# The R-side block write to DRAM on the Activation queue and its ordering with the lane load that follows

A Trainium2 kernel in raw Bass, reviewed for correctness before it was run.

## The reference

~~~python
import numpy as np
import jax
import jax.numpy as jnp
def _softmax(x, axis=-1):
    return jax.nn.softmax(x, axis=axis)
def _gelu(x):
    return jax.nn.gelu(x, approximate=True)
def _silu(x):
    return jax.nn.silu(x)
def _sigmoid(x):
    return jax.nn.sigmoid(x)
def _layernorm(x, axis=-1, eps=1e-05):
    m = jnp.mean(x, axis=axis, keepdims=True)
    v = jnp.var(x, axis=axis, keepdims=True)
    return (x - m) / jnp.sqrt(v + eps)
def _scatter_add(tgt, idx, src, axis=0):
    return tgt.at[idx].add(src)
def _segment_sum(src, seg, n):
    return jax.ops.segment_sum(src, seg, n)
kernel_name = 'mk_prb_d1_jaxref_r8_8d8976'
def setup_inputs(seed: int=0):
    np.random.seed(seed)
    _w = jnp.asarray
    def _L0_attn_setup():
        import jax, jax.numpy as jnp
        import numpy as np
        B, T, DM, H, DH = (4, 256, 128, 16, 64)
        DI = H * DH
        CLIP = 1.0
        LN_EPS = 1e-05
        key = jax.random.key(seed)
        ks = jax.random.split(key, 9)
        def xav(k, shape):
            lim = float(np.sqrt(6.0 / (shape[0] + shape[1])))
            return jax.random.uniform(k, shape, jnp.float32, -lim, lim)
        def kai(k, shape):
            lim = float(1.0 / np.sqrt(shape[1]))
            return jax.random.uniform(k, shape, jnp.float32, -lim, lim)
        return {'x': jax.random.normal(ks[0], (B, T, DM), jnp.float32), 'Wq': xav(ks[1], (DI, DM)), 'Wk': xav(ks[2], (DI, DM)), 'Wv': xav(ks[3], (DI, DM)), 'Wa': kai(ks[4], (DI, DM)), 'ba': jnp.full((DI,), 3.0, jnp.float32), 'Wb': kai(ks[5], (H, DM)), 'bb': jnp.zeros((H,), jnp.float32), 'Wg': kai(ks[6], (H, DM)), 'bg': jnp.zeros((H,), jnp.float32), 'WaR': kai(ks[7], (DI, DM)), 'baR': jnp.full((DI,), 3.0, jnp.float32), 'Wo': xav(ks[8], (DM, DI)), 'ln_w': jnp.ones((DM,), jnp.float32), 'ln_b': jnp.zeros((DM,), jnp.float32)}
    _L0_attn_in = _L0_attn_setup()
    def _L0_ffn_setup():
        import jax, jax.numpy as jnp
        import numpy as np
        D_IN, D_HID = (128, 512)
        def _ternary(key, shape):
            return jax.random.randint(key, shape, -1, 2).astype(jnp.float32)
        def _tlin(x, w, s):
            return jnp.einsum('bsi,oi->bso', x, w) * s
        key = jax.random.key(seed)
        ks = jax.random.split(key, 12)
        inv = lambda fan: 1.0 / np.sqrt(fan).astype(np.float32)
        return {'x': jax.random.normal(ks[0], (4, 256, D_IN), dtype=jnp.float32), 'w1_w': _ternary(ks[1], (D_HID, D_IN)), 'w1_s': jax.random.uniform(ks[2], (D_HID,), dtype=jnp.float32) * inv(D_IN), 'w2_w': _ternary(ks[3], (D_HID, D_IN)), 'w2_s': jax.random.uniform(ks[4], (D_HID,), dtype=jnp.float32) * inv(D_IN), 'h1_w': _ternary(ks[5], (D_HID, D_HID)), 'h1_s': jax.random.uniform(ks[6], (D_HID,), dtype=jnp.float32) * inv(D_HID), 'h2_w': _ternary(ks[7], (D_HID, D_HID)), 'h2_s': jax.random.uniform(ks[8], (D_HID,), dtype=jnp.float32) * inv(D_HID), 'w3_w': _ternary(ks[9], (D_IN, D_HID)), 'w3_s': jax.random.uniform(ks[10], (D_IN,), dtype=jnp.float32) * inv(D_HID)}
    _L0_ffn_in = _L0_ffn_setup()
    _d = {'L0_attn_x': _L0_attn_in['x'], 'L0_attn_Wq': _L0_attn_in['Wq'], 'L0_attn_Wk': _L0_attn_in['Wk'], 'L0_attn_Wv': _L0_attn_in['Wv'], 'L0_attn_Wa': _L0_attn_in['Wa'], 'L0_attn_ba': _L0_attn_in['ba'], 'L0_attn_Wb': _L0_attn_in['Wb'], 'L0_attn_bb': _L0_attn_in['bb'], 'L0_attn_Wg': _L0_attn_in['Wg'], 'L0_attn_bg': _L0_attn_in['bg'], 'L0_attn_WaR': _L0_attn_in['WaR'], 'L0_attn_baR': _L0_attn_in['baR'], 'L0_attn_Wo': _L0_attn_in['Wo'], 'L0_attn_ln_w': _L0_attn_in['ln_w'], 'L0_attn_ln_b': _L0_attn_in['ln_b'], 'L0_ffn_w1_w': _L0_ffn_in['w1_w'], 'L0_ffn_w1_s': _L0_ffn_in['w1_s'], 'L0_ffn_w2_w': _L0_ffn_in['w2_w'], 'L0_ffn_w2_s': _L0_ffn_in['w2_s'], 'L0_ffn_h1_w': _L0_ffn_in['h1_w'], 'L0_ffn_h1_s': _L0_ffn_in['h1_s'], 'L0_ffn_h2_w': _L0_ffn_in['h2_w'], 'L0_ffn_h2_s': _L0_ffn_in['h2_s'], 'L0_ffn_w3_w': _L0_ffn_in['w3_w'], 'L0_ffn_w3_s': _L0_ffn_in['w3_s']}
    _x0 = _d['L0_attn_x']
    _d['L0_attn_x'] = jax.random.normal(jax.random.fold_in(jax.random.key(seed), 1), (16, 256, 128), dtype=_x0.dtype)
    del _x0
    return _d
def reference(L0_attn_x, L0_attn_Wq, L0_attn_Wk, L0_attn_Wv, L0_attn_Wa, L0_attn_ba, L0_attn_Wb, L0_attn_bb, L0_attn_Wg, L0_attn_bg, L0_attn_WaR, L0_attn_baR, L0_attn_Wo, L0_attn_ln_w, L0_attn_ln_b, L0_ffn_w1_w, L0_ffn_w1_s, L0_ffn_w2_w, L0_ffn_w2_s, L0_ffn_h1_w, L0_ffn_h1_s, L0_ffn_h2_w, L0_ffn_h2_s, L0_ffn_w3_w, L0_ffn_w3_s):
    def _L0_attn_ref(x, Wq, Wk, Wv, Wa, ba, Wb, bb, Wg, bg, WaR, baR, Wo, ln_w, ln_b):
        import jax, jax.numpy as jnp
        import numpy as np
        B, T, DM, H, DH = (4, 256, 128, 16, 64)
        DI = H * DH
        CLIP = 1.0
        LN_EPS = 1e-05
        Bs, Ts, _ = x.shape
        residual = x
        mu = jnp.mean(x, -1, keepdims=True)
        var = jnp.mean((x - mu) ** 2, -1, keepdims=True)
        xn = (x - mu) / jnp.sqrt(var + LN_EPS) * ln_w + ln_b
        q = (xn @ Wq.T).reshape(Bs, Ts, H, DH)
        k = (xn @ Wk.T).reshape(Bs, Ts, H, DH)
        v = (xn @ Wv.T).reshape(Bs, Ts, H, DH)
        alpha = jax.nn.sigmoid(xn @ Wa.T + ba).reshape(Bs, Ts, H, DH)
        aR = jax.nn.sigmoid(xn @ WaR.T + baR).reshape(Bs, Ts, H, DH)
        beta = jax.nn.sigmoid(xn @ Wb.T + bb)
        gamma = jax.nn.sigmoid(xn @ Wg.T + bg)
        tm = lambda a: jnp.moveaxis(a, 1, 0)
        xs = (tm(q), tm(k), tm(v), tm(alpha), tm(aR), tm(beta), tm(gamma))
        S0 = jnp.zeros((Bs, H, DH, DH), x.dtype)
        def step(carry, inp):
            S, R = carry
            q_t, k_t, v_t, a_t, aR_t, b_t, g_t = inp
            kn = k_t / jnp.maximum(jnp.linalg.norm(k_t, axis=-1, keepdims=True), 1e-12)
            pred = jnp.einsum('bhji,bhj->bhi', S, kn)
            r = jnp.clip(v_t - pred, -CLIP, CLIP)
            S = a_t[..., None] * S
            kp = jnp.einsum('bhd,bhde->bhe', kn, S)
            S = S + b_t[..., None, None] * kn[..., None] * (v_t - kp)[..., None, :]
            o = jnp.einsum('bhji,bhj->bhi', S, q_t)
            R = aR_t[..., None] * R
            kpR = jnp.einsum('bhd,bhde->bhe', kn, R)
            R = R + g_t[..., None, None] * kn[..., None] * (r - kpR)[..., None, :]
            o = o + jnp.einsum('bhji,bhj->bhi', R, q_t)
            return ((S, R), o)
        _, os = jax.lax.scan(step, (S0, S0), xs)
        out = jnp.moveaxis(os, 0, 1).reshape(Bs, Ts, DI) @ Wo.T
        return out + residual
    def _L0_ffn_ref(x, w1_w, w1_s, w2_w, w2_s, h1_w, h1_s, h2_w, h2_s, w3_w, w3_s):
        import jax, jax.numpy as jnp
        import numpy as np
        D_IN, D_HID = (128, 512)
        def _ternary(key, shape):
            return jax.random.randint(key, shape, -1, 2).astype(jnp.float32)
        def _tlin(x, w, s):
            return jnp.einsum('bsi,oi->bso', x, w) * s
        h = jax.nn.silu(_tlin(x, w1_w, w1_s)) * _tlin(x, w2_w, w2_s)
        h = jax.nn.gelu(_tlin(h, h1_w, h1_s), approximate=False)
        h = jax.nn.gelu(_tlin(h, h2_w, h2_s), approximate=False)
        return _tlin(h, w3_w, w3_s)
    x = L0_attn_x
    xn = _layernorm(x, axis=-1)
    x = x + _L0_attn_ref(xn, L0_attn_Wq, L0_attn_Wk, L0_attn_Wv, L0_attn_Wa, L0_attn_ba, L0_attn_Wb, L0_attn_bb, L0_attn_Wg, L0_attn_bg, L0_attn_WaR, L0_attn_baR, L0_attn_Wo, L0_attn_ln_w, L0_attn_ln_b) + _L0_ffn_ref(xn, L0_ffn_w1_w, L0_ffn_w1_s, L0_ffn_w2_w, L0_ffn_w2_s, L0_ffn_h1_w, L0_ffn_h1_s, L0_ffn_h2_w, L0_ffn_h2_s, L0_ffn_w3_w, L0_ffn_w3_s)
    return x
_drawn_inputs = setup_inputs
def setup_inputs(seed=0):
    import zlib
    import numpy as np
    out = dict(_drawn_inputs(seed))
    spreads = {'L0_attn_ba': (3.0, 0.2),
     'L0_attn_bb': (0.0, 0.1),
     'L0_attn_bg': (0.0, 0.1),
     'L0_attn_baR': (3.0, 0.2),
     'L0_attn_ln_w': (1.0, 0.2),
     'L0_attn_ln_b': (0.0, 0.1)}
    factors = {}
    for name, (base, spread) in spreads.items():
        noise = np.random.default_rng([zlib.crc32(name.encode()), seed]).standard_normal(out[name].shape)
        drawn = base * np.exp(spread * noise) if base else spread * noise
        out[name] = jnp.asarray(drawn.astype(out[name].dtype))
    for name, factor in factors.items():
        out[name] = (out[name] * factor).astype(out[name].dtype)
    return out
~~~

## The kernel before

This version failed with a semaphore race:

~~~text
SemaphoreRace: Activation (I-55971) increments semaphore 174:n_out_r from 4032 to 4048 and is not ordered after SP (I-2014)'s wait for it >= 4032, which can be met by Activation (I-55927) (incremented it to 3984), Activation (I-55928) (incremented it to 4000), Activation (I-55929) (incremented it to 4016), Activation (I-55930) (incremented it to 4032) and also by Activation (I-55928) (incremented it to 4000), Activation (I-55929) (incremented it to 4016), Activation (I-55930) (incremented it to 4032) and this update: on hardware the wait may pass after either.
~~~

Parts that the change does not touch are left out, as marked.

~~~python
import math
from contextlib import ExitStack
import numpy as np
import concourse.bass as bass
from concourse import mybir
F32 = mybir.dt.float32
I32 = mybir.dt.int32
ALU = mybir.AluOpType
ACT = mybir.ActivationFunctionType
AX = mybir.AxisListType
P = 128
B, T, DM = 16, 256, 128
H, DH = 16, 64
DI = H * DH
HID = 512
NBLK = B * T // P
QD = H // 4
NQ = B * QD
LAST = NQ - 1
C = 64
NCH = T // C
SUB = 32
MID = SUB // 2 - 1
BASE = 16
NM = 2 * NCH * 2
RING = 4
EPS = 1e-5
NORM_MIN2 = 1e-24
NORM_SHIFT = 20
EXP_MAX = 180.0
FFN_TOK = 512
GROUPS = B * T // FFN_TOK
LANE_STEPS = 2 * (BASE - 1) + 1
OPS = 6
WCOLS = 5 * 256
KF_S, QF_S, KP_S, KF_R, QF_R = range(5)
M_ID, M_BD, M_TRI, M_Z0, M_Z1 = 0, 128, 256, 448, 480
NCONST = 512
SEMAPHORES = {
# ... lines 40 to 63 left out
    "pr_ps": "products in PSUM (6 a quad)", "pr_sb": "masked in SBUF (6 a quad)",
    "n_out": "N's diagonal blocks of S in DRAM (4 DMAs a quad)", "n_out_r": "R's (4 DMAs)", "n_in": "one block a lane (2 DMAs)",
    "lane_step": "GpSimd's steps of the substitution (LANE_STEPS a quad)",
    "x_out": "inverses of 16 in DRAM (2 DMAs)", "x_in": "on their blocks (4 DMAs)", "zt": "turned",
# ... lines 68 to 88 left out
def delta_rule_layer(nc, x, win, woT, wbg_in, bbg_in, nb_in, lnw, lnb,
                     w1T, w2T, h1T, h2T, w3T, s1, s2, sh1, sh2, s3, consts, out):
    ctx = ExitStack()
    with ctx:
        def sb(name, cols, dt=F32, rows=P):
            return ctx.enter_context(nc.sbuf_tensor(name, [rows, cols], dt))
        bank = [ctx.enter_context(nc.psum_tensor(f"bank{i}", [P, 512], F32)) for i in range(8)]
        s = {name: ctx.enter_context(nc.semaphore(name)) for name in SEMAPHORES}
# ... lines 97 to 109 left out
        with ExitStack() as pa:
            def sa(name, cols):
                return pa.enter_context(nc.sbuf_tensor(name, [P, cols], F32))
# ... lines 113 to 130 left out
        with ExitStack() as pb:
            def sbb(name, cols, rows=P):
                return pb.enter_context(nc.sbuf_tensor(name, [rows, cols], F32))
# ... lines 134 to 155 left out
            KQF = ring("KQF", RING, 5 * 2 * (T - C))
# ... lines 157 to 159 left out
            AS = ring("AS", 3, NCH * 2 * 3 * C)
            AR = ring("AR", 3, NCH * 2 * 2 * C)
# ... lines 162 to 165 left out
            XF = sbb("XF", NM * C)
# ... lines 167 to 179 left out
        n_dram = nc.dram_tensor("n_dram", (2, 4, NM, SUB, SUB), F32).ap()
        x_dram = nc.dram_tensor("x_dram", (2, 4, NM, SUB, SUB), F32).ap()
        beta_dram = nc.dram_tensor("beta_dram", (2 * H, B * T), F32).ap()
        acc_dram = nc.dram_tensor("acc_dram", (P, B * T), F32).ap()
# ... lines 184 to 202 left out
        def _(sp):
# ... lines 204 to 254 left out
            def blocks_out(n):
                need(sp, "pr_sb", OPS * n + NCH)
                need(sp, "n_in", (n - 1) * 2 * 16)
                for e in range(4):
                    quad, cols = slice(e * SUB, (e + 1) * SUB), slice(e % 2 * SUB, (e % 2 + 1) * SUB)
                    src = AS[n % 3][quad, :].rearrange("p (m k t) -> p m k t", m=2 * NCH, t=C)[:, :, 0, cols]
                    sp.dma_start(n_dram[n % 2, e, 0:2 * NCH].rearrange("m s t -> s m t"), src).then_inc(s["n_out"], 16)
            def lanes_in(n):
# ... lines 263 to 266 left out
                for j in range(2):
                    blk = slice(j * BASE, (j + 1) * BASE)
                    sp.dma_start(v3(lane_n[j * half_lanes:(j + 1) * half_lanes, :], BASE),
                                 n_dram[n % 2].rearrange("e m s t -> (e m) s t")[:, blk, blk]).then_inc(s["n_in"], 16)
            def load_acc(b):
                need(sp, "acc_out", 16)
# ... lines 273 to 856 left out
                if e:
                    add_out(k - 1)
                if d:
                    s_right(k, 2)
                if l:
                    turn_inverse(k + 1)
                if d:
                    r_state(k, 1)
                if a:
                    scale_k(k + 3)
                if d:
                    s_state(k, 2)
                if a:
                    own_half(k + 3)
                if d:
                    s_clip(k, 2)
                    r_right(k, 2)
                if a:
                    operands_k(k + 3)
                if l:
                    level0(k + 1)
                    turn_level0(k + 1)
                if d:
                    s_right(k, 3)
                if a:
                    operands_q(k + 3)
                if d:
                    r_state(k, 2)
                if a:
                    operands_prev(k + 3)
                if d:
                    s_clip(k, 3)
                    r_right(k, 3)
                if l:
                    level1(k + 1)
            for k in range(-3, LAST + 2):
                body(k)
        @block.gpsimd
        def _(pool):
            def far(n):
                need(pool, "cum", 2 * n + 2)
                need(pool, "e_k", n)
                cm = v3(cum[:, :], NM)
                anchor = cm[:, :, SUB + MID:SUB + MID + 1]
                pool.tensor_tensor(v3(dk[:, 4 * T:6 * T], NM), cm[:, :, 0:SUB], anchor.to_broadcast([P, NM, SUB]), ALU.subtract)
                pool.tensor_tensor(v3(dk[:, 6 * T:], NM), anchor, cm[:, :, C - 1:C], ALU.subtract).then_inc(s["dfar"], 1)
            def against_state(n):
                r = n % RING
                need(pool, "e_full", n + 1)
                need(pool, "kn", n + 1)
                need(pool, "q_sb", n + 1)
                need(pool, "cl_s", n + 1)
                need(pool, "o_ps", n - RING + 1)
                kv = v4(KQF[r][:, :], 5, 2)
                ef = v4(efull[:, :], 2, 2)
                def late(t):
                    return v3(t[:, :], 2)[:, :, C:].unsqueeze(1).to_broadcast([P, 2, 2, T - C])
                pool.tensor_tensor(kv[:, KF_S:KF_R + 1:3], ef, late(kn), ALU.mult).then_inc(s["kf"], 1)
                pool.tensor_tensor(kv[:, QF_S:QF_R + 1:3], ef, late(q), ALU.mult)
                pool.tensor_scalar(v3(ea1[:, :], 2), v3(ea[:, 0:2 * T], 2)[:, :, C:], 1.0, None, ALU.add).then_inc(s["ea1"], 1)
                need(pool, "kf", n + 1)
                need(pool, "ea1", n + 1)
                pool.tensor_tensor(kv[:, KP_S], v3(ea1[:, :], 2), kv[:, KF_S], ALU.mult).then_inc(s["kfull"], 1)
            def far_half(n):
                need(pool, "e_k", n + 1)
                need(pool, "kb", n + 1)
                need(pool, "pr_ps", OPS * n)
                need(pool, "kend", n)
                pool.tensor_tensor(v3(Kt[:, :], NM)[:, :, SUB:2 * SUB], v3(ek[:, 4 * T:6 * T], NM), v3(kb[:, :], NM)[:, :, 0:SUB], ALU.mult).then_inc(s["kfar"], 1)
            def to_end(n):
                need(pool, "kdiag", n + 1)
                need(pool, "kfar", n + 1)
                need(pool, "kT_ps", 2 * n)
                pool.tensor_tensor(v4(kend[:, :], 4, 3), v4(Kt[:, :], 4, NCH)[:, :, 0:3, SUB:],
                                   v3(ek[:, 6 * T:], 4)[:, :, 0:3].unsqueeze(3).to_broadcast([P, 4, 3, C]), ALU.mult).then_inc(s["kend"], 1)
            def small_inverses(n):
                L = P
                done = n * LANE_STEPS
                need(pool, "x_out", n * 2 * 16)
                pool.tensor_copy(lane_x[:, :], lane_id[:, :]).then_inc(s["lane_step"], 1)
                need(pool, "n_in", (n + 1) * 2 * 16)
                xv = v3(lane_x[:, :], BASE)
                for m in range(BASE - 1):
                    rows = BASE - 1 - m
                    tv = lane_t[:, 0:rows * (m + 1)].rearrange("p (t j) -> p t j", t=rows)
                    need(pool, "lane_step", done + 2 * m + 1)
                    pool.tensor_tensor(tv, lane_n[:, m * BASE + m + 1:(m + 1) * BASE].unsqueeze(2).to_broadcast([L, rows, m + 1]),
                                       xv[:, m, 0:m + 1].unsqueeze(1).to_broadcast([L, rows, m + 1]), ALU.mult).then_inc(s["lane_step"], 1)
                    need(pool, "lane_step", done + 2 * m + 2)
                    pool.tensor_tensor(xv[:, m + 1:, 0:m + 1], xv[:, m + 1:, 0:m + 1], tv, ALU.subtract).then_inc(s["lane_step"], 1)
            def body(k):
                if on(k + 1):
                    small_inverses(k + 1)
                if on(k + 3):
                    far(k + 3)
                    against_state(k + 3)
                    far_half(k + 3)
                    to_end(k + 3)
            pool.wait_ge(s["ffn_added"], GROUPS + 1)
            pool.wait_ge(s["acc_out"], 16)
            for t in [lane_id, XF]:
                pool.memset(t[:, :], 0.0)
            pool.drain().then_inc(s["zeroed"], 1)
            pool.wait_ge(s["zeroed"], 2)
            pool.memset(lane_id[:, 0:BASE * BASE:BASE + 1], 1.0)
            pool.drain().then_inc(s["ready"], 1)
            pool.wait_ge(s["ready"], 2)
            for k in range(-3, LAST + 2):
                body(k)
        @block.scalar
        def _(act):
            def stats(i, src, dst):
                act.wait_ge(s["x_ready"], i + 1)
                act.activation(dst[:, :], src[:, :], ACT.Square).then_inc(s["xc_sq"], 1)
                act.wait_ge(s["stat_ready"], i + 1)
                act.activation(st[:, 2 * NBLK:3 * NBLK], st[:, NBLK:2 * NBLK], ACT.Sqrt, bias=small[:, 2:3]).then_inc(s["rstd_sq"], 1)
            stats(0, xc, sq)
            stats(1, sq, acc)
            act.wait_ge(s["ld_small"], 16 * 5)
            for norm in range(2):
                for gr in range(8):
                    act.wait_ge(s["xnT_ps"], 8 * norm + gr + 1)
                    if norm == 0:
                        act.activation(xnT[:, gr * 512:(gr + 1) * 512], bank[gr][:, :], ACT.Copy).then_inc(s["xnT_sb"], 1)
                    else:
                        act.activation(xhT[:, gr * 512:(gr + 1) * 512], bank[gr][:, :], ACT.Identity, scale=lnp[:, 0:1], bias=lnp[:, 1:2]).then_inc(s["xnT_sb"], 1)
            for n in range(8):
                act.wait_ge(s["bg_ps"], n + 1)
                act.activation(btab[0:2 * H, n * 512:(n + 1) * 512], bank[n][0:2 * H, :], ACT.Sigmoid, bias=bbg[0:2 * H, :]).then_inc(s["bg_ready"], 1)
            act.wait_ge(s["ld_ffn"], 16 * 10)
            with act.Fori(0, GROUPS) as gi:
                for o in range(4):
                    act.wait_ge(s["up_ps"], gi * 4 + o + 1)
                    act.activation(silu[:, o * FFN_TOK:(o + 1) * FFN_TOK], bank[2 * (o % 2)][:, :], ACT.Silu, scale=sc[:, o:o + 1]).then_inc(s["silu_sb"], 1)
                for o in range(4):
                    act.wait_ge(s["g1_ps"], gi * 4 + o + 1)
                    act.activation(hB[:, o * FFN_TOK:(o + 1) * FFN_TOK], bank[4 + o % 2][:, :], ACT.Gelu, scale=sc[:, 8 + o:9 + o]).then_inc(s["g1_sb"], 1)
                for o in range(4):
                    act.wait_ge(s["g2_ps"], gi * 4 + o + 1)
                    act.activation(hA[:, o * FFN_TOK:(o + 1) * FFN_TOK], bank[6 + o % 2][:, :], ACT.Gelu, scale=sc[:, 12 + o:13 + o]).then_inc(s["g2_sb"], 1)
            act.wait_ge(s["ready"], 2)
            act.wait_ge(s["nba"], 1)
            def squares(n):
                need(act, "k_ps", n + 1)
                act.activation(ksq[:, :], PA0[:, :], ACT.Square).then_inc(s["k_sq"], 1)
            def copy_q(n):
                need(act, "q_ps", n + 1)
                need(act, "kq", n)
                need(act, "kfull", n)
                act.activation(q[:, :], PA1[:, :], ACT.Copy).then_inc(s["q_sb"], 1)
            def gate(n, y):
                need(act, ("a_ps", "r_ps")[y], n + 1)
                if y == 0:
                    need(act, "kq", n)
                    need(act, "kfull", n)
                for p in range(2):
                    col = (n % QD) * 4 + y * 2 + p
                    ins = act.activation(ea[:, (y * 2 + p) * T:(y * 2 + p + 1) * T], PA1[:, p * T:(p + 1) * T], ACT.Exp, scale=-1.0, bias=nba[:, col:col + 1])
                ins.then_inc(s[("ea_sb", "er_sb")[y]], 1)
            def log_decay(n, y):
                need(act, ("cl_s", "cl_r")[y], n + 1)
                o = slice(y * 2 * T, (y + 1) * 2 * T)
                act.activation(dk[:, o], ea[:, o], ACT.Ln, bias=small[:, 0:1]).then_inc(s[("ls_sb", "lr_sb")[y]], 1)
            def norms(n):
                need(act, "n2_cl", n + 1)
                act.activation(n2[:, :], n2[:, :], ACT.Ln, scale=float(2 ** NORM_SHIFT)).then_inc(s["rn_ln"], 1)
                need(act, "rn_ln", n + 1)
                act.activation(n2[:, :], n2[:, :], ACT.Exp, scale=-0.5, bias=small[:, 1:2]).then_inc(s["rn_sb"], 1)
            def copy_v(n):
                need(act, "v_ps", n + 1)
                need(act, "sr_sub", 4 * (n - RING + 1))
                act.activation(vt[n % RING][:, :], PA1[:, :], ACT.Copy).then_inc(s["vt_sb"], 1)
            def from_begin(n):
                need(act, "cum", 2 * n + 2)
                need(act, "kfull", n)
                need(act, "rs_sb", 3 * (n - RING + 1))
                act.activation(dec[n % RING][:, :], v3(cum[:, :], NM)[:, :, C - 1], ACT.Exp, scale=-1.0)
                act.activation(v3(efull[:, :], 4), v3(cum[:, :], 4)[:, :, C:], ACT.Exp, scale=-1.0).then_inc(s["e_full"], 1)
            def from_anchor(n):
                need(act, "dm", n + 1)
                need(act, "kq", n)
                act.activation(erel[:, :], dk[:, 0:4 * T], ACT.Exp, scale=-1.0).then_inc(s["e_rel"], 1)
            def to_anchor(n):
                need(act, "dfar", n + 1)
                need(act, "kdiag", n)
                need(act, "kend", n)
                act.activation(ek[:, :], dk[:, :], ACT.Exp).then_inc(s["e_k"], 1)
            def copy_kend(n):
                need(act, "rs_ps", 3 * (n - RING + 1))
                for y in range(2):
                    need(act, "kT_ps", 2 * n + y + 1)
                    act.activation(kendT[n % RING][:, y * 2 * (T - C):(y + 1) * 2 * (T - C)], (PA0, PA1)[y][:, 0:2 * (T - C)], ACT.Copy).then_inc(s["kT_sb"], 1)
            def level0(n):
                need(act, "nx0", n + 1)
                act.activation(P0[:, :], IV[:, 0:NM * BASE], ACT.Copy, scale=-1.0).then_inc(s["p0_sb"], 1)
            def level1(n):
                need(act, "nx1", n + 1)
                act.activation(P1[:, :], IV[:, :], ACT.Copy, scale=-1.0).then_inc(s["p1_sb"], 1)
            def blocks_out(n):
                need(act, "pr_sb", OPS * (n + 1))
                need(act, "n_in", (n - 1) * 2 * 16)
                for e in range(4):
                    quad, cols = slice(e * SUB, (e + 1) * SUB), slice(e % 2 * SUB, (e % 2 + 1) * SUB)
                    src = AR[n % 3][quad, :].rearrange("p (m k t) -> p m k t", m=2 * NCH, t=C)[:, :, 0, cols]
                    act.dma_start(n_dram[n % 2, e, 2 * NCH:4 * NCH].rearrange("m s t -> s m t"), src).then_inc(s["n_out_r"], 16)
            def s_solved(n, c):
                need(act, "sy_ps", 4 * n + c + 1)
                act.activation(yS[c % 2][:, :], SB[:, P:2 * P], ACT.Copy).then_inc(s["sy_sb"], 1)
            def r_solved(n, c):
                need(act, "ry_ps", 4 * n + c + 1)
                act.activation(yR[c % 2][:, :], RB[:, P:2 * P], ACT.Copy).then_inc(s["ry_sb"], 1)
            def copy_out(n):
                need(act, "o_ps", n + 1)
                need(act, "out_ps", n)
                act.activation(oS[:, :].rearrange("p (r c t) -> p c r t", r=2, c=NCH), v4(OB[:, :], NCH, 2), ACT.Copy).then_inc(s["o_sb"], 1)
            def body(k):
                a, b, l, d, e = on(k + 3), on(k + 2), on(k + 1), on(k), on(k - 1)
                if a:
                    squares(k + 3)
                if e:
                    copy_out(k - 1)
                if a:
                    copy_q(k + 3)
                if d:
                    s_solved(k, 0)
                if a:
                    gate(k + 3, 0)
                    gate(k + 3, 1)
                if d:
                    r_solved(k, 0)
                if a:
                    log_decay(k + 3, 0)
                    log_decay(k + 3, 1)
                if d:
                    s_solved(k, 1)
                if a:
                    norms(k + 3)
                    from_begin(k + 3)
                if d:
                    r_solved(k, 1)
                if b:
                    blocks_out(k + 2)
                if a:
                    from_anchor(k + 3)
                if d:
                    s_solved(k, 2)
                if a:
                    to_anchor(k + 3)
                    copy_v(k + 3)
                if l:
                    level0(k + 1)
                if d:
                    r_solved(k, 2)
                if b:
                    copy_kend(k + 2)
                if d:
                    s_solved(k, 3)
                if l:
                    level1(k + 1)
                if d:
                    r_solved(k, 3)
            for k in range(-3, LAST + 2):
                body(k)
def kernel(**inputs):
    import concourse.bacc as _bacc
    from concourse import mybir as _mybir
    from concourse.bass_utils import run_bass_kernel_spmd as _run
    a = {k.removeprefix("L0_"): np.asarray(w) for k, w in inputs.items()}
    arrays = {
        "x": a["attn_x"].reshape(B * T, DM),
        "win": np.concatenate(
            [a[f"attn_{w}"].reshape(QD, 4 * DH, DM).transpose(0, 2, 1) for w in ("Wq", "Wk", "Wa", "WaR")]
            + [a["attn_Wv"].reshape(QD, 2, 2, DH, DM).transpose(0, 4, 2, 1, 3).reshape(QD, DM, 4 * DH)], axis=2).reshape(QD * DM, WCOLS),
        "woT": a["attn_Wo"].T,
        "wbg": np.stack([a["attn_Wb"], a["attn_Wg"]]).reshape(2, QD, 2, 2, DM).transpose(4, 1, 3, 0, 2).reshape(DM, 2 * H),
        "bbg": np.stack([a["attn_bb"], a["attn_bg"]]).reshape(2, QD, 2, 2).transpose(1, 3, 0, 2).reshape(2 * H, 1),
        "nb": np.stack([a["attn_ba"].reshape(QD, 2, P), a["attn_baR"].reshape(QD, 2, P)], axis=1).transpose(3, 0, 1, 2).reshape(P, 4 * QD),
        "lnw": a["attn_ln_w"].reshape(DM, 1), "lnb": a["attn_ln_b"].reshape(DM, 1),
        "w1T": a["ffn_w1_w"].T, "w2T": a["ffn_w2_w"].T, "h1T": a["ffn_h1_w"].T, "h2T": a["ffn_h2_w"].T,
        "w3T": a["ffn_w3_w"].T,
        **{n: a[k].reshape(HID // P, P).T for n, k in (("s1", "ffn_w1_s"), ("s2", "ffn_w2_s"), ("sh1", "ffn_h1_s"), ("sh2", "ffn_h2_s"))},
        "s3": a["ffn_w3_s"],
        "consts": constant_tiles().reshape(P, NCONST),
    }
    nc = _bacc.Bacc("TRN2", target_bir_lowering=False, num_devices=1)
    feed, args = {}, []
    for name, w in arrays.items():
        w = np.ascontiguousarray(w)
        feed[f"in_{name}"] = w
        args.append(nc.dram_tensor(f"in_{name}", w.shape, _mybir.dt.from_np(w.dtype), kind="ExternalInput").ap())
    out = nc.dram_tensor("out_y", (B * T, DM), F32, kind="ExternalOutput").ap()
    delta_rule_layer(nc, *args, out)
    r = _run(nc, [feed], core_ids=[0])
    return r.results[0]["out_y"].reshape(B, T, DM)
~~~

## The change

For each quad of heads, the diagonal blocks of the R system are written to `n_dram` by four DMAs on the Activation queue, while SP writes the S blocks and later gathers both into one block per lane for GpSimd's substitution. The change makes Activation's write for quad n wait until the lane loads of quad n-1 have landed. No increment of `n_out_r` for one quad can then be in flight while SP still waits for the previous quad's. The two-deep rotation of `n_dram` and everything downstream stay as they were.

~~~diff
--- before.py
+++ after.py
@@ -1053,9 +1053,9 @@
                 need(act, "nx1", n + 1)
                 act.activation(P1[:, :], IV[:, :], ACT.Copy, scale=-1.0).then_inc(s["p1_sb"], 1)
             def blocks_out(n):
                 need(act, "pr_sb", OPS * (n + 1))
-                need(act, "n_in", (n - 1) * 2 * 16)
+                need(act, "n_in", n * 2 * 16)
                 for e in range(4):
                     quad, cols = slice(e * SUB, (e + 1) * SUB), slice(e % 2 * SUB, (e % 2 + 1) * SUB)
                     src = AR[n % 3][quad, :].rearrange("p (m k t) -> p m k t", m=2 * NCH, t=C)[:, :, 0, cols]
                     act.dma_start(n_dram[n % 2, e, 2 * NCH:4 * NCH].rearrange("m s t -> s m t"), src).then_inc(s["n_out_r"], 16)
~~~

## The check

The check is the build for the chip, then a run in the instruction-level simulator with its race detector on. The run must end, and the outputs must be finite and agree with the reference within bounds. The ways it can end:

A. it passes
B. a data race: two accesses to the same memory (SBUF, PSUM or DRAM) that nothing orders, a PSUM bank conflict among them
C. a semaphore race: a wait that different increments can meet, or an increment or clear that is not ordered with a wait and can change what the wait sees
D. deadlock or hang: instructions wait on each other for ever, whether the build finds the cycle, the simulator stops, or the run times out
E. NaN or inf turns up in an output or on the way
F. wrong values: finite, but they differ from the reference by more than the check allows
G. a read of memory that was never written or still holds another tile's data, or an access out of bounds
H. the build refuses the kernel: no space, an operand or instruction that the hardware rules do not allow, or a check of the builder such as low-precision accumulation
I. the chip stops the program with an error

## The review, before the run

**The race that was reported.** `NQ` is 64, and each quad adds 4 × 16 = 64 to `n_out_r`. The wait for 4032 = 63 × 64 is therefore SP's wait for quad 62, in `lanes_in(62)`. The update from 4032 to 4048 is the first DMA of Activation's `blocks_out(63)`.

Counting Activation instructions from I-55930 confirms this. The rest of body 60 takes 27. Body 61 without its `a` parts takes 11 up to `blocks_out`, then two waits, then the DMA, which is I-55971.

The old wait, `(n - 1) * 2 * 16`, proved only that `lanes_in(61)` had landed. The Trainium skill, "DMA: Bandwidth & Descriptors", warns that two DMAs in flight on one semaphore can satisfy a wait before the earlier one has landed.

**`n_out_r` after the change.** `need(act, "n_in", n * 2 * 16)` requires `lanes_in(0)` to `lanes_in(n-1)` to have landed, at two DMAs of 16 each. SP issues the loads of n-1 after its wait for the blocks of n-1. The wait for n × 64 therefore precedes every DMA of `blocks_out(n)`. For n = 63 the new threshold is 2016, which needs both loads of quad 62. Nothing increments `n_out_r` after quad 63.

**`n_in`, with its stronger waiter.** The next increments come from `lanes_in(n)`. That load needs the R blocks of quad n, and `blocks_out(n)` issues them only after Activation's new wait, so they cannot overtake it. The loads of n-1 write the single `lane_n`, so they must follow GpSimd's use of quad n-2. GpSimd begins that use with `need(pool, "n_in", (n + 1) * 2 * 16)`, so the older pair has landed by then.

**Deadlock.** This is the main new risk, because Activation in body n-2 now blocks on SP's load of n-1.
- That load needs the blocks of n-1, issued in Activation's body n-3, and `lane_n` released by `small_inverses(n-2)`.
- GpSimd runs `small_inverses(n-2)` first in body n-3, after finishing quad n-1's operands in body n-4. Neither depends on Activation past `blocks_out(n)`.
- SP's body is hidden, so an earlier SP wait could in principle close a cycle.
- The old report argues against that. It came only at n = 63, where `a` is off. For smaller n, some chain through the `a` parts already ordered SP's wait before Activation's DMAs. SP's order is the same at n = 63 apart from the missing `a` and tail work.
- At the start, n = 0 asks for 0. n = 1 asks for 32, from `lanes_in(0)`, whose inputs come from body -2.

**DRAM reuse.** `n_dram[n % 2]` is overwritten by quad n and was last read by `lanes_in(n-2)`. The new wait implies that read has landed. S and R write disjoint ranges, `0:2 * NCH` and `2 * NCH:4 * NCH`.

**`AR` ring.** The source is guarded by `need(act, "pr_sb", OPS * (n + 1))`. The slot is rewritten by quad n+3. By then quad n's inverse has gone through SP's wait, GpSimd and `turn_inverse(n)` in Vector's body n-1. All the masks had run by the old failure.

**S side.** SP both issues and waits on `n_out`, so its program order decides, and the change does not touch it.

**Shapes, numerics and build.** No access pattern, dtype or allocation changes, and the old version was built and simulated as far as quad 63. The change cannot alter values except through ordering.

**Least trusted place.** The drain after quad 63 deserves the least trust. With `a`, `b` and then `l` off, chains that ordered other semaphores disappear, as this one did. The candidates are the round trip through `x_dram` and the last output stores, whose SP code is not shown. The visible GpSimd waits on `x_out`, `n_in` and `lane_step` are explicit and do not depend on `a`.

Chances: A 0.78, B 0.04, C 0.07, D 0.05, E 0.01, F 0.03, G 0.01, H 0.005, I 0.005.

Forecast: A

## The result

The version passed the check. It also gave the right result on a Trainium2 chip.

## Why

**The semaphore that failed.** Each quad adds 4 × 16 = 64 to `n_out_r`. The failed wait for 4032 = 63 × 64 is SP's wait for quad 62's R blocks, and the four DMAs that raise the count from 3968 to 4032 belong to quad 62. I-55971 is the first DMA of `blocks_out(63)`.

The count bears this out. After I-55930, Activation's body 60 has 27 instructions left. Body 61, with `a` off, has 11 before `blocks_out(63)`, then two waits, then the DMA: 41 in all.

**Why the old wait was too weak.** `need(act, "n_in", (n - 1) * 2 * 16)` at n = 63 asks for 1984. That shows only that the loads of quads 0 to 61 have landed. SP could still be waiting for quad 62's blocks while Activation raised the same semaphore for quad 63.

**Why the new wait holds.** `need(act, "n_in", n * 2 * 16)` asks for 2016 at n = 63. `n_in` gets 2 × 16 a quad from `lanes_in`, so 2016 needs both loads of quad 62. SP issues those after its wait for quad 62's blocks, so that wait is over before Activation issues any DMA of quad 63. The same holds for every n. No load of quad n can fill the count early, since it needs the R blocks that sit behind this wait.

**No cycle.**
- In code order SP's `lanes_in(n-1)` needs the R blocks of n-1, which Activation issues in body n-3, one body before `blocks_out(n)`.
- The waiter is Activation in body n-2, at the top of `blocks_out(n)`. The holder is SP's load of n-1, which lies upstream of it.
- That load reuses the lane tile, so it also needs GpSimd to be done with quad n-2. GpSimd runs `small_inverses(n-2)` first in body n-3, ahead of that body's work on quad n.
- At the start, n = 0 asks for 0, and n = 1 asks for 32, which quad 0's loads supply.

The run ended, so the SP code that is left out closes no cycle either.

**DRAM reuse.** `n_dram[n % 2]` was last read by the loads of n-2. The new threshold covers those and one quad more. S and R write the disjoint ranges `0:2 * NCH` and `2 * NCH:4 * NCH`.

**Slips that would break it.** One quad less is the version before, and it raced. One quad more, `(n + 1) * 2 * 16`, would make `blocks_out(0)` wait for 32 from loads that need the very blocks it has yet to issue: a deadlock (not run). Moving the wait below the loop over `e` would let the DMAs go first and bring the race back (not run).

**What is not settled.** The detector reported only quad 63. A likely reason is that body 61 is the first with `b` on and `a` off, so Activation skips waits such as those of `squares`, `copy_q`, `gate` and `log_decay`. Which of them ordered SP's wait for smaller n is not shown. The place of SP's wait on `n_out_r` ahead of its loads, and the order that guards the reuse of the lane tile and of `AR`, lie in lines left out; the old report shows that SP has the wait, and the pass is the evidence for the rest. The time cost of the stricter wait is not shown.

## On a chip

The run on the chip gave the right result, but one good run does not prove an order. The Trainium skill's DMA page says that DMAs from one issuing engine need not complete in order and that two in flight on one semaphore can satisfy a wait early, so the safety rests on the code's wait on `n_in` rather than on the timing seen.

## The review in hindsight

The forecast of A was right. The deciding step was turning 4032 into 63 × 64 and naming the update as the first DMA of `blocks_out(63)`, with a count of 41 Activation instructions that fits the two printed numbers. From there, "The wait for n × 64 therefore precedes every DMA of `blocks_out(n)`" closes the race for all n, and the check that quad n's loads cannot fill `n_in` early closes the counter-case.

The deadlock part was softer. "For smaller n, some chain through the `a` parts already ordered SP's wait before Activation's DMAs" was inferred from the report naming only quad 63, and the chain itself was not traced. The review marked this as an argument rather than a proof, and the run bears out its conclusion. The drain after quad 63, named as least trusted, held.

## What to carry to other kernels

When a semaphore counts DMAs over many trips and those of two trips could be in flight at once, one cure is to make the issuer of the next trip wait for something that can happen only after the consumer's wait for the last trip. Compute which trip a threshold really proves: here `(n - 1) * 2 * 16` and `n * 2 * 16` differ by one quad, and that was the whole race. Check the last trips of a software pipeline separately, since stages that switch off take their waits with them. Then check that the stronger wait asks for nothing that the waiter itself has yet to issue.
